# A change to a kernel

A Trainium2 kernel in raw Bass. Each change is traced through the code before it is run; then its result is given, and at the end why.

## The inputs

From the reference program:

~~~python
kernel_name = 'mk_metaformer_d4_conv_nhwc256_r4_ac9c43'
~~~

The reference program's inputs, by name, type and shape:

~~~text
x: float32 [8, 32, 32, 64]
L0_ffn_Wr: float32 [64, 8]
L0_ffn_br: float32 [8]
L0_ffn_ln_g: float32 [8, 64]
L0_ffn_ln_b: float32 [8, 64]
L0_ffn_W1: float32 [8, 64, 256]
L0_ffn_b1: float32 [8, 256]
L0_ffn_W2: float32 [8, 256, 64]
L0_ffn_b2: float32 [8, 64]
L1_conv_w1: float32 [1, 1, 64, 16]
L1_conv_b1: float32 [1, 1, 1, 16]
L1_conv_w2: float32 [3, 3, 64, 16]
L1_conv_b2: float32 [1, 1, 1, 16]
L1_conv_w3: float32 [1, 1, 64, 1]
L1_conv_b3: float32 [1, 1, 1, 1]
L1_ffn_Wr: float32 [64, 8]
L1_ffn_br: float32 [8]
L1_ffn_ln_g: float32 [8, 64]
L1_ffn_ln_b: float32 [8, 64]
L1_ffn_W1: float32 [8, 64, 256]
L1_ffn_b1: float32 [8, 256]
L1_ffn_W2: float32 [8, 256, 64]
L1_ffn_b2: float32 [8, 64]
L2_conv_z1: float32 [64, 16]
L2_conv_z2: float32 [144, 16]
L2_conv_z3: float32 [16, 64]
L2_conv_bn1_bias: float32 [16]
L2_conv_bn1_weight: float32 []
L2_conv_bn2_bias: float32 [16]
L2_conv_bn2_weight: float32 []
L2_conv_bn3_bias: float32 [64]
L2_conv_bn3_weight: float32 []
L2_ffn_router_w: float32 [8, 64]
L2_ffn_w1: float32 [8, 682, 64]
L2_ffn_w2: float32 [8, 64, 682]
L2_ffn_w3: float32 [8, 682, 64]
L3_conv_weights: float32 [32, 32, 32, 32, 2]
L3_conv_pct: float32 [32, 33, 32]
L3_conv_w: float32 [32]
L3_ffn_router_w: float32 [8, 64]
L3_ffn_w1: float32 [8, 682, 64]
L3_ffn_w2: float32 [8, 64, 682]
L3_ffn_w3: float32 [8, 682, 64]
~~~

## The kernel

This version passes the check below. Parts that the changes do not touch are left out, as marked.

~~~python
import math
from contextlib import ExitStack
import numpy as np
import concourse.bass as bass
from concourse import mybir
F32 = mybir.dt.float32
F32R = mybir.dt.float32r
I32 = mybir.dt.int32
ALU = mybir.AluOpType
ACT = mybir.ActivationFunctionType
AX = mybir.AxisListType
P = 128
BATCH, SIDE, CH = 8, 32, 64
B4, B2 = 4, 2
TILES = B2 * SIDE
GROUP = 4
GROUPS = TILES // GROUP
NTOK = GROUP * P
# ... lines 19 to 40 left out
def norm_vector(nc, dve, k, ch, squared, rooted, twice=False, into=None):
# ... lines 42 to 53 left out
    scale = k.rstd
    if twice:
# ... lines 56 to 60 left out
        scale = k.mean
# ... lines 62 to 81 left out
class TurnSems:
    def __init__(self, sem):
        self.split_hi, self.split, self.turned, self.kept = (
            sem(n) for n in ("split_hi", "split", "turned", "kept"))
# ... lines 86 to 94 left out
def turn_vector(nc, dve, k, s, columns, beside_pair=None):
    def take(g, slot):
        dve.wait_ge(s.multiplied, g + 1)
        product = k.small_ps[slot][:, 0:GROUP * 2 * columns].rearrange("p (t a n) -> p t n a", a=2, n=columns)
        nc.vector.tensor_reduce(k.R[:, bass.ds(g * GROUP, GROUP), :], product, AX.X, ALU.add).then_inc(s.taken, 1)
    def split(g, slot, first):
        tiles = k.normed[:, bass.ds(g * GROUP, GROUP), :]
        if not first:
            dve.wait_ge(s.turned, g - 1)
# ... lines 104 to 131 left out
def turn_tensor(nc, pe, k, s, keep, columns):
    def turn(g, slot, first):
# ... lines 134 to 142 left out
        last.then_inc(s.turned, 1)
    def product(g, slot, first):
# ... lines 145 to 162 left out
def turn_scalar(nc, act, k, s, keep, columns, before_pair=None):
    def step(g, slot, first):
        act.wait_ge(s.turned, g + 1)
        if keep:
            nc.scalar.copy(k.T[:, bass.ds(g * NTOK, NTOK)], k.turn_ps[slot][:, :]).then_inc(s.kept, 1)
        if columns:
            if not first:
                act.wait_ge(s.multiplied, g - 1)
            nc.scalar.copy(k.ring[:, slot, :], k.turn_ps[slot][:, :]).then_inc(s.ringed, 1)
# ... lines 172 to 186 left out
def norm_turn_vector(nc, dve, k, ch, s, columns, squared, rooted, twice=False):
# ... lines 188 to 197 left out
    def scale(q, beside=None):
# ... lines 199 to 230 left out
    scale(0, beside=2)
# ... lines 232 to 259 left out
class PlainSems:
    def __init__(self, sem):
        self.turned, self.kept, self.multiplied, self.small_loaded = (
            sem(n) for n in ("turned", "kept", "multiplied", "small_loaded"))
def plain_norm_vector(nc, dve, k, ch, squared, rooted, twice):
# ... lines 265 to 273 left out
    def scale(q, beside=None):
# ... lines 275 to 295 left out
    scale(0, beside=2)
    variance(1)
    scale(1, beside=3)
# ... lines 299 to 302 left out
def plain_turn_tensor(nc, pe, k, vec, s, columns, beside=None):
    def turn(g):
# ... lines 305 to 312 left out
        last.then_inc(s.turned, 1)
    def product(g):
# ... lines 315 to 330 left out
def plain_norm_turn_scalar(nc, act, k, vec, s, squared, rooted, eps, twice):
# ... lines 332 to 343 left out
    def keep(q):
        for g in range(q * SUPERS // QUARTERS, (q + 1) * SUPERS // QUARTERS):
            act.wait_ge(s.turned, g + 1)
            nc.scalar.copy(k.T[:, g * NTOK:(g + 1) * NTOK], k.turn_ps[g % 2][:, :]).then_inc(s.kept, 1)
# ... lines 348 to 362 left out
def logits_vector(nc, ch, k, twice):
    for half in (0, 1):
        product = k.small_ps[half][:, 0:TILES // 2 * E].rearrange("p (t e) -> p t e", e=E)
        L = k.R[:, half:TILES:2, :]
        if twice:
            scale = k.root2[:, half:TILES:2].unsqueeze(2).to_broadcast([P, TILES // 2, E])
            ch.link(nc.vector.tensor_tensor(L, product, scale, ALU.mult))
        else:
            ch.link(nc.vector.tensor_copy(L, product))
def gates_vector(nc, dve, k, ch, exped, add):
    choose_vector(nc, dve, k, ch, exped, add)
    W, F, shape = k.G, k.first, [P, TILES, E]
    for one, top in ((W, k.top1), (F, k.top2)):
        ch.link(nc.vector.tensor_tensor(one[:, :, :], one[:, :, :], top[:, :].unsqueeze(2).to_broadcast(shape),
                                        ALU.mult))
    ch.link(nc.vector.tensor_tensor(W[:, :, :], W[:, :, :], F[:, :, :], ALU.add))
def choose_vector(nc, dve, k, ch, exped, add):
    L, C, F, W = k.R, k.cum, k.first, k.G
    shape = [P, TILES, E]
    def wide(t):
        return t[:, :].unsqueeze(2).to_broadcast(shape)
    if k.router_bias is not None:
        ch.link(nc.vector.tensor_tensor(L[:, :, :], L[:, :, :],
                                        k.router_bias[:, :].unsqueeze(1).to_broadcast(shape), ALU.add))
# ... lines 387 to 416 left out
def moe_stage(nc, sem, k, name):
# ... lines 418 to 420 left out
    UNITS = 4
    dram = k.dram
    halves_of = [(half, slice(half * CH, (half + 1) * CH)) for half in (0, 1)]
    with ExitStack() as ctx:
        def sb(n, shape, dt=F32):
            return ctx.enter_context(nc.sbuf_tensor(f"{name}_{n}", shape, dt))
# ... lines 427 to 439 left out
        with ExitStack() as inner:
            def sbi(n, shape, dt=F32):
                return inner.enter_context(nc.sbuf_tensor(f"{name}_{n}", shape, dt))
            def psi(n, shape):
                return inner.enter_context(nc.psum_tensor(f"{name}_{n}", shape, F32))
            raw = sbi("raw", [P, E, hid])
            plain_memory(k, psi, E)
            bias_ps = psi("bias_ps", [P, 512])
# ... lines 448 to 500 left out
        with ExitStack() as inner:
            def sbi(n, shape, dt=F32):
                return inner.enter_context(nc.sbuf_tensor(f"{name}_{n}", shape, dt))
            def psi(n):
                return inner.enter_context(nc.psum_tensor(f"{name}_{n}", [P, NTOK], F32))
            HELD = 2 * UNITS
            up_ps = [psi(f"up_ps{i}") for i in range(UNITS)]
            y_ps = [psi(f"y_ps{i}") for i in (0, 1)]
            gate_ps, out_ps = psi("gate_ps"), psi("out_ps")
            hidden = sbi("hidden", [P, HELD, NTOK])
# ... lines 511 to 514 left out
            up_done, hidden_done, down_done = (sem(f"{name}_{n}") for n in ("up_done", "hidden_done", "down_done"))
# ... lines 516 to 521 left out
            def _(pe):
                def up_step(g, n, first):
                    p, c = divmod(n, chunks)
                    for j in range(UNITS):
                        half, (_, rows) = j // 2, halves_of[j % 2]
                        if not (first and n == 0):
                            pe.wait_ge(hidden_done, UNITS * (steps * g + n - 1) + j + 1)
                        nc.tensor.matmul(up_ps[j][:, :], up_w[rows, 2 * p + half, c * P:(c + 1) * P],
# ... lines 530 to 539 left out
                def down_step(g, n, first):
                    p, c = divmod(n, chunks)
                    pe.wait_ge(hidden_done, UNITS * (steps * g + n + 1))
                    if c == 0 and not (first and p == 0):
                        pe.wait_ge(y_gated, 2 * (PAIRS * g + p))
                    for th in (0, 1):
                        for half, rows in halves_of:
                            slot = n % 2 * UNITS + 2 * half + th
                            last = nc.tensor.matmul(y_ps[th][rows, :], down[:, 2 * p + half, c, :],
                                                    hidden[:, slot, :], start=(c == 0), stop=(c == chunks - 1))
                        last.then_inc(down_done, 1)
                def turn_back(g, first):
# ... lines 552 to 554 left out
                    for i in range(GROUP):
                        for th in (0, 1):
                            at = (2 * i + th) * CH
                            last = nc.tensor.matmul(out_ps[:, at:at + CH], total[:, th, i * P:(i + 1) * P],
                                                    k.fold[:, :], start=True, stop=True)
# ... lines 560 to 576 left out
            def _(act):
                def copy_gates(g, n, first):
# ... lines 579 to 582 left out
                    nc.scalar.copy(gates[:, p % 2, th, :], gate_ps[:, :]).then_inc(gates_copied, 1)
                def super_group(g, first):
                    for n in range(steps):
# ... lines 586 to 588 left out
                        for j in range(UNITS):
                            at = (2 * p + j // 2) * chunks + c
                            act.wait_ge(up_done, UNITS * (steps * g + n) + j + 1)
                            nc.scalar.activation(hidden[:, n % 2 * UNITS + j, :], up_ps[j][:, :], ACT.Gelu,
                                                 bias=b1[:, at:at + 1], scale=1.0).then_inc(hidden_done, 1)
# ... lines 594 to 598 left out
            def _(pool):
                def super_group(g, first):
                    for n in range(steps):
# ... lines 602 to 605 left out
                        nc.gpsimd.tensor_copy(spread[:, n % 2, :, :].rearrange("p t (a c) -> p t a c", a=2),
                                              cols.unsqueeze(3).to_broadcast([P, GROUP, 2, CH]))\
# ... lines 608 to 612 left out
            def _(dve):
                def gate(g, p, first):
                    for th in (0, 1):
                        dve.wait_ge(down_done, 2 * (steps * g + p * chunks + chunks - 1) + th + 1)
                        dve.wait_ge(gates_copied, steps * g + 2 * p + th + 1)
                        if p == 0 and not first:
                            dve.wait_ge(turned_back, g)
                        target = total[:, th, :] if p == 0 else gated[:, p % 2, th, :]
                        nc.vector.scalar_tensor_tensor(target, y_ps[th][:, :], b2[:, p:p + 1], gates[:, p % 2, th, :],
                                                       ALU.add, ALU.mult).then_inc(y_gated, 1)
                    if p > 0:
                        for th in (0, 1):
                            dve.wait_ge(y_gated, 2 * (PAIRS * g + p) + th + 1)
                            if p > 1:
                                dve.wait_ge(pair_added, 2 * ((PAIRS - 2) * g + p - 2) + th + 1)
                            nc.vector.tensor_tensor(total[:, th, :], total[:, th, :], gated[:, p % 2, th, :], ALU.add)\
                                .then_inc(y_summed if p == PAIRS - 1 else pair_added, 1)
                def add(g):
                    dve.wait_ge(turned_back, g + 1)
                    x = k.X[:, bass.ds(g * 2 * GROUP, 2 * GROUP), :]
                    nc.vector.tensor_tensor(x, out_ps[:, :].rearrange("p (t c) -> p t c", c=CH), x,
                                            ALU.add).then_inc(x_added, 1)
                def super_group(g, first):
                    if not first:
                        gate(g - 1, PAIRS - 1, False)
                    gate(g, 0, first)
                    if not first:
                        add(g - 1)
                    for p in range(1, PAIRS - 1):
                        gate(g, p, first)
# ... lines 643 to 646 left out
                gate(SUPERS - 1, PAIRS - 1, False)
                add(SUPERS - 1)
TOKENS = TILES * P
SUB = 2
BLOCK = SUB * P
HELD = 26
# ... lines 653 to 658 left out
REGION = tuple((t1 - t0) * P // BLOCK + 1 for t0, t1 in RANGES)
BLOCKS = tuple(2 * (t1 - t0) * P // BLOCK + SPARES for t0, t1 in RANGES)
# ... lines 661 to 663 left out
SLOT_BLOCKS = sum(BLOCKS)
PADS = 2 * E + 2 * SPARES
ROW = CH + 2
Y_ROWS = 2 * TOKENS + PADS * BLOCK
SIZE, CHUNKS = 114, 6
UP_COLS = SIZE * CHUNKS
WEIGHT_COLS = UP_COLS + CHUNKS * CH
CONSTS = {}
def const_columns():
    at = 0
    for n, width in (("order", E), ("tri", E * E), ("region", 2 * E), ("step", 2 * E), ("numbers", max(BLOCKS)),
                     ("token", TILES), ("pad_dest", PADS * SUB)):
# ... lines 676 to 682 left out
        self.L, self.marked, self.soft, self.G, self.F, self.S, self.place = (
            sb(n, [P, TILES, E]) for n in ("L", "marked", "soft", "G", "F", "S", "place"))
# ... lines 685 to 694 left out
def sparse_stage(nc, sem, k, name):
    dram = k.dram
    blocks_of_rows = k.slots.rearrange("(b p j) c -> b p j c", p=P, j=SUB)
    with ExitStack() as ctx:
        def sb(n, shape, dt=F32):
            return ctx.enter_context(nc.sbuf_tensor(f"{name}_{n}", shape, dt))
# ... lines 701 to 703 left out
        block_expert, block_place = sb("block_expert", [P, SLOT_BLOCKS], I32), sb("block_place", [P, SLOT_BLOCKS], I32)
        weights = sb("weights", [P, WEIGHTS, WEIGHT_COLS])
        pads = sb("pads", [P, PADS, SUB, ROW])
# ... lines 707 to 713 left out
        with ExitStack() as inner:
            def sbi(n, shape, dt=F32):
                return inner.enter_context(nc.sbuf_tensor(f"{name}_{n}", shape, dt))
            def psi(n, shape):
                return inner.enter_context(nc.psum_tensor(f"{name}_{n}", shape, F32))
            turn_ps = [psi(f"turn_ps{i}", [P, NTOK]) for i in (0, 1)]
            small_ps = [[psi(f"small_ps{h}{half}", [P, 512]) for half in (0, 1)] for h in (0, 1)]
            before_ps, all_ps = psi("before_ps", [P, 512]), psi("all_ps", [P, 512])
# ... lines 722 to 731 left out
            turned, kept, multiplied, placed, rows_set = (
                sem(f"{name}_{n}") for n in ("turned", "kept", "multiplied", "placed", "rows_set"))
            token, pad_dest = r.const("token"), r.const("pad_dest").rearrange("p (r j) -> p r j", j=SUB)
# ... lines 735 to 737 left out
            def _(dve):
                ch = Chain(dve, vec)
                k.at = ch.at
                def over_channels(t, n):
                    return t.unsqueeze(2).to_broadcast([P, n, CH])
# ... lines 743 to 752 left out
                def scale(i):
# ... lines 754 to 758 left out
                def choose(h):
# ... lines 760 to 764 left out
                    order = r.const("order").unsqueeze(1).to_broadcast([P, n, E])
                    def wide(t):
                        return t.unsqueeze(2).to_broadcast([P, n, E])
# ... lines 768 to 774 left out
                    for half in (0, 1):
                        product = small_ps[h][half][:, t0 // 2 * E:t1 // 2 * E].rearrange("p (t e) -> p t e", e=E)
                        ch.link(nc.vector.tensor_copy(r.L[:, t0 + half:t1:2, :], product))
# ... lines 778 to 818 left out
                def table(h):
# ... lines 820 to 822 left out
                    ch.link(nc.vector.tensor_scalar(r.count[:, :], r.count[:, :], 1.0 / BLOCK, None, ALU.mult))
                    ch.link(nc.vector.tensor_tensor(short, numbers[:, 0:m].unsqueeze(1).to_broadcast([P, E, m]),
                                                    r.count[:, :].unsqueeze(2).to_broadcast([P, E, m]), ALU.is_lt))
                    ch.link(nc.vector.tensor_reduce(r.blocks[:, :], short, AX.X, ALU.add))
                    square = r.wide[:, 0:E * E].rearrange("p (e f) -> p e f", e=E)
                    ch.link(nc.vector.tensor_tensor(square, r.const("tri").rearrange("p (e f) -> p e f", e=E),
                                                    r.blocks[:, :].unsqueeze(1).to_broadcast([P, E, E]), ALU.mult))
# ... lines 830 to 834 left out
                    ch.link(nc.vector.tensor_tensor(past, numbers[:, 0:nb].unsqueeze(1).to_broadcast([P, E, nb]),
                                                    r.starts[:, :].unsqueeze(2).to_broadcast([P, E, nb]), ALU.is_ge))
                    ch.link(nc.vector.tensor_tensor(weighed, past,
                                                    r.steps[:, :].unsqueeze(2).to_broadcast([P, E, nb]), ALU.mult))
# ... lines 839 to 849 left out
                scale(0)
                variance(1)
                scale(1)
# ... lines 853 to 864 left out
                scale(2)
# ... lines 866 to 869 left out
                scale(3)
# ... lines 871 to 876 left out
            def _(sp):
                for half in (0, 1):
                    sp.dma_start(router[half * CH:(half + 1) * CH, :], dram[f"{name}_router"])\
# ... lines 880 to 885 left out
                for h in (0, 1):
                    sp.wait_ge(vec, k.at[f"ends{h}"])
                    _, ends = nc.values_load_multi_w_load_instructions(
                        pad_slot[0:1, h, :], engines=(mybir.EngineType.SP,), min_val=0,
                        max_val=(ALL_BLOCKS - 1) * BLOCK,
                        skip_runtime_bounds_check_because="a region holds every token and a block more")
                    for e in range(E):
                        sp.dma_start(k.slots[bass.ds(ends[e], BLOCK), :].rearrange("(p j) c -> p (j c)", j=SUB),
# ... lines 894 to 896 left out
            def _(pe):
                def turn(g):
# ... lines 899 to 908 left out
                    last.then_inc(turned, 1)
                def product(h, g):
                    pe.wait_ge(kept, g + 1)
                    for i in range(GROUP):
                        pair = g * GROUP + i
                        for half in (0, 1):
                            rows_of = slice(half * CH, (half + 1) * CH)
                            last = nc.tensor.matmul(small_ps[h][half][:, pair * E:(pair + 1) * E],
# ... lines 917 to 930 left out
                for h in (0, 1):
                    turn(groups[h][0])
                    for g in groups[h]:
                        if g + 1 in groups[h]:
                            turn(g + 1)
                        product(h, g)
                    counts(h)
            @block.scalar
            def _(act):
# ... lines 940 to 943 left out
                def take_root(i):
                    t0, t1 = PARTS[i]
                    act.wait_ge(vec, k.at[f"var{i}"])
                    nc.scalar.activation(root[:, t0:t1], var[:, t0:t1], ACT.Sqrt, bias=k.eps_t[:, :], scale=1.0 / CH)\
                        .then_inc(rooted, 1)
                def keep(i):
                    t0, t1 = PARTS[i]
                    for g in range(t0 // (2 * GROUP), t1 // (2 * GROUP)):
                        act.wait_ge(turned, g + 1)
                        if g >= 2:
                            act.wait_ge(multiplied, g - 1)
                        nc.scalar.copy(ring[:, g % 2, :], turn_ps[g % 2][:, :]).then_inc(kept, 1)
                def lay_rows(i):
                    t0, t1 = PARTS[i]
                    act.wait_ge(vec, k.at[f"normed{i}"])
                    for c in (0, 1):
                        nc.scalar.copy(rows[c][:, t0:t1, 0:CH], k.D[:, t0:t1, :]).then_inc(rows_set, 1)
# ... lines 961 to 974 left out
                exponents(0)
                square(2)
                take_root(2)
                square(3)
                take_root(3)
                keep(2)
                keep(3)
                lay_rows(2)
                lay_rows(3)
                exponents(1)
            @block.gpsimd
            def _(pool):
                pool.wait_ge(rows_set, 4)
                for c in (0, 1):
                    pool.wait_ge(vec, k.at[f"slots0{c}"])
                    for tile in range(*RANGES[0]):
                        store_row(0, c, tile)
                pool.wait_ge(rows_set, 8)
        with ExitStack() as inner:
            def sbi(n, shape, dt=F32):
                return inner.enter_context(nc.sbuf_tensor(f"{name}_{n}", shape, dt))
# ... lines 996 to 1007 stand in the diff
            x_loaded = [sem(f"{name}_x_loaded{i}") for i in range(HELD)]
            w_loaded = [sem(f"{name}_w_loaded{i}") for i in range(WEIGHTS)]
            y_stored = [sem(f"{name}_y_stored{i}") for i in range(HELD)]
            first_back = sem(f"{name}_first_back")
            x_turned, x_copied, up_done, silu_done, hidden_done = (
                sem(f"{name}_{n}") for n in ("x_turned2", "x_copied", "up_done", "silu_done", "hidden_done"))
            down_done, y_kept, folded, y_ready = (
                sem(f"{name}_{n}") for n in ("down_done", "y_kept", "folded", "y_ready"))
            weights_of = dram[f"{name}_weights"]
            back = [source.rearrange("(p t) c -> p t c", p=P)
                    for source in (k.results[0:TOKENS, :], k.results[TOKENS:2 * TOKENS, :])]
            back_to = (k.D, second)
            TAIL = 6
            tail = [(SPLIT + i * (TILES - SPLIT) // TAIL, SPLIT + (i + 1) * (TILES - SPLIT) // TAIL)
                    for i in range(TAIL)]
            tail_back = [sem(f"{name}_tail_back{i}") for i in range(TAIL)]
            summed = [sem(f"{name}_summed{c}") for c in (0, 1)]
            X_LEAD = 2
            block = inner.enter_context(nc.Block())
            @block.sync
            def _(sp):
# ... lines 1029 to 1033 left out
                def load_x(place, b):
                    if b >= HELD:
                        sp.wait_ge(y_stored[b % HELD], 2 * 16 * (b // HELD))
# ... lines 1037 to 1039 left out
                    sp.dma_start(xin[:, b % HELD, :, :].rearrange("p j c -> p (j c)"),
                                 blocks_of_rows[bass.ds(place, 1), :, :, :].rearrange("b p j c -> p (b j c)"))\
                        .then_inc(x_loaded[b % HELD], 16)
# ... lines 1043 to 1053 left out
                for first in range(0, SLOT_BLOCKS, TURN):
                    experts = registers(block_expert, first, TURN)
                    places = registers(block_place, first + X_LEAD, min(TURN, SLOT_BLOCKS - first - X_LEAD))
                    for b in range(first, first + TURN):
                        load_weights(experts[b - first], b)
                        if b + X_LEAD < SLOT_BLOCKS:
                            load_x(places[b - first], b + X_LEAD)
                    if first + TURN == SLOT_BLOCKS - TURN:
                        for b in range(BLOCKS[0]):
                            sp.wait_ge(y_stored[b], 2 * 16)
                        for c in (0, 1):
                            sp.dma_start(back_to[c][:, 0:SPLIT, :], back[c][:, 0:SPLIT, :]).then_inc(first_back, 16)
                for b in range(HELD):
                    sp.wait_ge(y_stored[b], 2 * 16 * (SLOT_BLOCKS // HELD))
                for i, (t0, t1) in enumerate(tail):
                    for c in (0, 1):
                        sp.dma_start(back_to[c][:, t0:t1, :], back[c][:, t0:t1, :]).then_inc(tail_back[i], 16)
            @block.gpsimd
            def _(pool):
                for t in range(*RANGES[1]):
                    for c in (0, 1):
                        store_row(1, c, t)
                for b in range(SLOT_BLOCKS):
                    pool.wait_ge(y_ready, b + 1)
                    for j in range(SUB):
                        nc.gpsimd.indirect_dma_start(
                            k.results,
                            bass.IndirectOffsetOnAxis(xin[:, b % HELD, j, CH + 1:CH + 2].bitcast(I32), 0),
                            yout[:, b % HELD, j, :], None).then_inc(y_stored[b % HELD], 16)
# ... lines 1083 to 1111 stand in the diff
                    last.then_inc(down_done, 1)
                def fold(b):
                    pe.wait_ge(y_kept, b + 1)
                    if b > 0:
                        pe.wait_ge(y_ready, b)
                    for j in range(SUB):
                        last = nc.tensor.matmul(out_ps[:, j * CH:(j + 1) * CH],
                                                y_half[:, b % 2, j * P:(j + 1) * P], k.fold[:, :],
                                                start=True, stop=True)
                    last.then_inc(folded, 1)
                turn_x(0)
# ... lines 1123 to 1137 stand in the diff
            @block.scalar
# ... lines 1139 to 1187 stand in the diff
                        if c:
                            dve.wait_ge(summed[0], n + 1)
                        nc.vector.tensor_tensor(k.X[:, t0:t1, :], k.X[:, t0:t1, :], back_to[c][:, t0:t1, :], ALU.add)\
                            .then_inc(summed[c], 1)
                dve.wait_ge(first_back, 32)
                add(0, SPLIT)
                for i, (t0, t1) in enumerate(tail):
                    n = i + 1
                    dve.wait_ge(tail_back[i], 32)
                    add(t0, t1)
                dve.wait_ge(summed[1], TAIL + 1)
def dct_stage(nc, sem, k):
    QUADS = 4
    CG = CH // QUADS
    with ExitStack() as ctx:
        def sb(n, shape, dt=F32):
            return ctx.enter_context(nc.sbuf_tensor(f"dct_{n}", shape, dt))
        def psum(n):
            return ctx.enter_context(nc.psum_tensor(f"dct_{n}", [P, 4, P], F32))
        k.sq = sb("sq", [P, TILES, CH])
        k.mean, k.var, k.root, k.rstd = (sb(n, [P, TILES]) for n in ("mean", "var", "root", "rstd"))
        normed = sb("normed", [P, B2, CH, SIDE])
# ... lines 1210 to 1224 left out
        def copy(engine, wait, start):
            for j in range(start, 8, 2):
                wait(w_done, j + 1)
                b2, q = banks[j]
                engine(cols[:, b2, 4 * q:4 * q + 4, :], w_ps[j % 4][:, :, :]).then_inc(copied[start], 1)
# ... lines 1230 to 1242 left out
        def _(dve):
# ... lines 1244 to 1247 left out
            copy(nc.vector.tensor_copy, dve.wait_ge, 0)
# ... lines 1249 to 1253 left out
        def _(act):
            norm_scalar(nc, act, k, k.at, vec, squared, rooted, k.eps_c[:, :])
            copy(nc.scalar.copy, act.wait_ge, 1)
            move(nc.scalar.copy, act.wait_ge, 1)
# ... lines 1258 to 1277 left out
def sht_stage(nc, sem, k):
    M8, M4, L8, L4 = 8, 4, 8, 4
    RI = 2
# ... lines 1281 to 1283 left out
    with ExitStack() as ctx:
        def sb(n, shape, dt=F32):
            return ctx.enter_context(nc.sbuf_tensor(f"sht_{n}", shape, dt))
# ... lines 1287 to 1299 left out
        with ExitStack() as inner:
            def sbi(n, shape, dt=F32):
                return inner.enter_context(nc.sbuf_tensor(f"sht_{n}", shape, dt))
# ... lines 1303 to 1308 left out
            def _(sp):
                for half in (0, 1):
                    r = slice(half * CH, (half + 1) * CH)
# ... lines 1312 to 1345 left out
        with ExitStack() as inner:
            def sbi(n, shape, dt=F32):
                return inner.enter_context(nc.sbuf_tensor(f"sht_{n}", shape, dt))
# ... lines 1349 to 1396 left out
            def _(act):
                for m8 in range(M8 + 1):
                    if m8 < M8:
                        copy_spec(nc.scalar.copy, act.wait_ge, m8, (2, 3))
                    if m8 >= 1:
# ... lines 1402 to 1405 left out
                        nc.scalar.copy(mixed[:, n % 2, :, :], mixed_ps[n % 2][:, :, :]).then_inc(mixed_copied, 1)
# ... lines 1407 to 1438 left out
        with ExitStack() as inner:
            def sbi(n, shape, dt=F32):
                return inner.enter_context(nc.sbuf_tensor(f"sht_{n}", shape, dt))
            def psi(n, shape):
                return [inner.enter_context(nc.psum_tensor(f"sht_{n}{i}", shape, F32)) for i in (0, 1)]
            back = sbi("back", [P, MODES, B2, RI * SIDE])
            lat = sbi("lat", [P, B2, SIDE, RI, MODES])
            turned = sbi("modes", [P, 2, 4, P])
            lat_ps, turn_ps, out_ps = (psi("lat_ps", [P, 4, B2, RI, SIDE]), psi("modes_ps", [P, 4, P]),
                                       psi("out_ps", [P, 4, P]))
# ... lines 1449 to 1463 left out
            def _(pe):
# ... lines 1465 to 1483 left out
                def fourier(j):
# ... lines 1485 to 1487 left out
                    for i in range(4):
                        last = nc.tensor.matmul(out_ps[j % 2][:, i, :], turned[:, j % 2, i, :], inverse[:, :],
# ... lines 1490 to 1498 left out
            def _(act):
                for m8 in range(0, M8):
                    act.wait_ge(lat_done, m8 + 1)
                    for b2 in range(B2):
                        last = nc.scalar.copy(lat[:, b2, :, :, 4 * m8:4 * m8 + 4].rearrange("p o r m -> p m r o"),
                                              lat_ps[m8 % 2][:, :, b2])
                    last.then_inc(lat_copied, 1)
                for j in range(8):
# ... lines 1507 to 1509 left out
                    nc.scalar.copy(turned[:, j % 2], turn_ps[j % 2][:, :, :]).then_inc(modes_copied, 1)
            @block.vector
            def _(dve):
                for j in range(8):
                    dve.wait_ge(out_done, j + 1)
                    x = k.X[:, 8 * j:8 * j + 8, :].rearrange("p t c -> p (t c)")
                    nc.vector.tensor_tensor(x, out_ps[j % 2][:, :, :].rearrange("p a b -> p (a b)"), x, ALU.add)\
                        .then_inc(out_added, 1)
def dconv_stage(nc, sem, k):
# ... lines 1519 to 1521 left out
    with ExitStack() as ctx:
        def sb(n, shape, dt=F32):
            return ctx.enter_context(nc.sbuf_tensor(f"dc_{n}", shape, dt))
        k.T = sb("T", [P, TILES * P], F32R)
        T_im = k.T[:, :].rearrange("p (a h b w) -> p a h b w", a=B2, h=SIDE, b=B4)
        after = sb("after", [P, B2, SIDE, B4, SIDE])
# ... lines 1528 to 1539 left out
        with ExitStack() as inner:
            def sbi(n, shape, dt=F32):
                return inner.enter_context(nc.sbuf_tensor(f"dc_{n}", shape, dt))
# ... lines 1543 to 1586 left out
            def _(dve):
# ... lines 1588 to 1590 left out
                ch.link(nc.vector.tensor_copy(scan[:, 0, :], k.fold[:, :]))
                ch.link(nc.vector.memset(scan[:, 1, :], 0.0), "scan0")
                for i in range(STEPS):
                    dve.wait_ge(mapped, 2 * i + 1)
                    ch.link(nc.vector.tensor_copy(scan_t[:, :], map_ps[:, 0:P]), f"turned{i}")
# ... lines 1596 to 1599 left out
                for copy in (0, 1):
                    ch.link(nc.vector.tensor_copy(first[0][:, copy, :], scan[:, 0, :]))
                    ch.link(nc.vector.tensor_tensor(first[1][:, copy, :], scan[:, 0, :],
                                                    first[0][:, copy, :].bitcast(F32), ALU.subtract))
# ... lines 1604 to 1621 left out
            def _(pe):
                pe.wait_ge(loaded, N_LOADS * 16)
                for i in range(STEPS):
# ... lines 1625 to 1627 left out
                    pe.wait_ge(vec, k.at[f"turned{i}"])
# ... lines 1629 to 1641 left out
        with ExitStack() as inner:
            def sbi(n, shape, dt=F32):
                return inner.enter_context(nc.sbuf_tensor(f"dc_{n}", shape, dt))
# ... lines 1645 to 1658 left out
            def _(pool):
# ... lines 1660 to 1663 left out
                for g in range(STEPS - 1):
                    for j in (0, 1):
                        for edge, shape in ((fresh[j][g][:, 0:SIDE:SIDE - 1, :], [96, 2, PAD]),
                                            (fresh[j][g][:, 1:SIDE - 1, 0:PAD:PAD - 1], [96, SIDE - 2, 2])):
                            nc.gpsimd.tensor_copy(edge, nil[:, :].unsqueeze(2).to_broadcast(shape))\
# ... lines 1669 to 1722 left out
            def _(act):
                def put(out, in_, bias):
                    return nc.scalar.activation(out, in_, ACT.Relu, bias=bias, scale=1.0)
                act.wait_ge(bordered[0], 1)
                with act.Fori(0, B4) as i:
                    fill_before(act, put, 0, i)
                    for g in range(STEPS - 1):
                        for j in (0, 1):
                            act.wait_ge(parts_ready[j], (STEPS - 1) * i + g + 1)
                            centre = fresh[j][g][32:64, :, 1:SIDE + 1]
                            nc.scalar.copy(fresh[j][g][0:32, 1:SIDE, 1:SIDE + 1], centre[:, 0:SIDE - 1, :])
                            nc.scalar.copy(fresh[j][g][64:96, 0:SIDE - 1, 1:SIDE + 1], centre[:, 1:SIDE, :])\
# ... lines 1735 to 1758 left out
        with ExitStack() as inner:
            out_ps = [inner.enter_context(nc.psum_tensor(f"dc_out_ps{j}", [P, 8, CH], F32)) for j in (0, 1)]
# ... lines 1761 to 1763 left out
            def _(pe):
                for n in range(TILES // 8):
                    if n >= 2:
                        pe.wait_ge(added, n - 1)
                    for i in range(8):
                        b2, h = divmod(8 * n + i, SIDE)
                        last = nc.tensor.matmul(out_ps[n % 2][:, i, :], after[:, b2, h].rearrange("p b w -> p (b w)"),
# ... lines 1771 to 1773 left out
            def _(dve):
                for n in range(TILES // 8):
                    dve.wait_ge(done, n + 1)
                    x = k.X[:, 8 * n:8 * n + 8, :]
                    nc.vector.tensor_tensor(x, out_ps[n % 2][:, :, :], x, ALU.add).then_inc(added, 1)
# ... lines 1779 to 1791 left out
    def step(self, engine, issue, after=None):
# ... lines 1793 to 1842 left out
        self.tt(out, y, y, ALU.mult, after=[("vector", self.t.count["vector"])])
# ... lines 1844 to 1848 left out
        self.stt(b, y, 0.15, b, ALU.is_lt, ALU.mult, after=self.own())
        self.stt(out, a, 0.5, b, ALU.mult, ALU.add, after=self.own())
# ... lines 1851 to 1862 left out
        self.tt(n, n, p, ALU.mult, after=self.own())
# ... lines 1864 to 1868 left out
        self.rec(inverse, n, after=self.own())
        self.tt(factor, factor, inverse, ALU.mult, after=self.own())
# ... lines 1871 to 1880 left out
        self.tt(factor, factor, a, ALU.mult, after=self.own())
# ... lines 1882 to 1925 left out
        last = [start, start]
# ... lines 1927 to 1952 left out
        self.tt(sq, s, s, ALU.mult, after=self.own())
# ... lines 1954 to 1957 left out
        A, S = ALU.add, ALU.mult
# ... lines 1959 to 1983 left out
        self.act(a, a, ACT.Tanh, scale=0.5)
# ... lines 1985 to 2027 left out
        self.tt(bU, den, bY, S, after=own())
        self.stt(bU, ca, bm, bU, S, A, after=own())
        self.ts(n, bm, 2.0, S, -1.0, A, after=own())
        self.ts(al, bU, m2, S, -1.0, S, after=own())
        self.stt(al, mU, n, al, S, A, after=own())
        self.ts(be, mU, b2, S, after=own())
        self.tt(be, bU, be, ALU.subtract, after=own())
        self.tt(d, b2, m2, S, after=own())
        self.stt(d, bm, -2.0, d, S, A, after=own())
        self.ts(d, d, 1.0, A, TINY, ALU.max, after=own())
        self.rec(d, d, after=own())
        self.ts(d, d, 2.0, S, after=own())
        self.ts(al, al, d, S, after=own())
        self.ts(be, be, d, S, after=own())
# ... lines 2042 to 2046 left out
        self.tt(at, at, r_un, S, after=own())
        self.ts(at, at, ib, S, after=own())
        uL, bL, LL, f = r_un, self.tmp(), self.tmp(), self.tmp()
        self.tt(uL, ca, mU, S, after=own())
        self.tt(LL, den, y2, S, after=own())
        self.tt(f, ca, dx, S, after=own())
        self.tt(LL, LL, f, A, after=own())
        self.tt(LL, LL, den, S, after=own())
        self.tt(LL, LL, uL, A, after=own())
        self.tt(f, al, bU, S, after=own())
        self.stt(LL, f, 2.0, LL, S, A, after=own())
        self.tt(f, be, mU, S, after=own())
        self.stt(LL, f, 2.0, LL, S, A, after=own())
        self.ts(bL, al, b2, S, after=own())
        self.stt(bL, be, bm, bL, S, A, after=own())
        self.tt(f, al, bL, S, after=own())
        self.tt(LL, LL, f, A, after=own())
        self.ts(f, al, bm, S, after=own())
        self.stt(f, be, m2, f, S, A, after=own())
        self.tt(f, f, be, S, after=own())
        self.tt(LL, LL, f, A, after=own())
        self.ts(LL, LL, TINY, ALU.max, after=own())
        self.tt(bL, bL, bU, A, after=own())
        self.rec(e, ib, after=own())
        self.tt(ca_mu, ca, be, A, after=own())
# ... lines 2072 to 2074 left out
        self.act(be, mU, ACT.Tanh, scale=e)
        self.rec(f, mU, after=own())
        self.tt(at, at, f, S, after=own())
# ... lines 2078 to 2095 left out
        self.tt(w1, self.over_t(bias, c), self.over_c(al, c), S, after=own())
        self.tt(w2, self.over_t(mu, c), self.over_c(ca_mu, c), S, after=own())
        self.tt(w1, w1, w2, A, after=own())
        self.tt(Y, Y, w1, A, after=own())
        self.squares(y2, Y, w1)
        self.root(n_out, y2)
        self.ts(factor, y2, 0.0, S, 1.0, A, after=own())
# ... lines 2103 to 2109 left out
def hyper_stage(nc, sem, k):
    dram = k.dram
    K9 = 3 * 2 * (CMID + 1)
    with ExitStack() as ctx:
        def sb(n, shape, dt=F32):
            return ctx.enter_context(nc.sbuf_tensor(f"hyp_{n}", shape, dt))
        def psum(n, shape):
            return ctx.enter_context(nc.psum_tensor(f"hyp_{n}", shape, F32))
# ... lines 2118 to 2169 left out
        def _(pool):
# ... lines 2171 to 2177 left out
            nc.gpsimd.tensor_copy(shifted[:, :, :, :].rearrange("p a d n -> p (a d n)"),
                                  nil.to_broadcast([K9, 2 * 3 * NTOK])).then_inc(zeroed, 1)
# ... lines 2180 to 2257 left out
        def windows(me, eng, t):
            if me == "tensor":
# ... lines 2260 to 2268 left out
                def product(g):
# ... lines 2270 to 2286 left out
            if me == "scalar":
                for g in range(GROUPS):
# ... lines 2289 to 2292 left out
                    for dx in range(3):
                        dst = shifted[:, g % 2, dx, :].rearrange("p (r w) -> p r w", w=SIDE)
                        a, z = max(0, 1 - dx), min(SIDE, SIDE + 1 - dx)
                        nc.scalar.copy(dst[:, :, a:z], src[:, :, a + dx - 1:z + dx - 1]).then_inc(win_copied, 1)
# ... lines 2297 to 2346 left out
def program(nc, dram, scratch, slots, results, out):
    with ExitStack() as ctx:
        def sb(n, shape, dt=F32):
            return ctx.enter_context(nc.sbuf_tensor(n, shape, dt))
        def sem(n):
            return ctx.enter_context(nc.semaphore(n))
# ... lines 2353 to 2356 left out
        k.fold = sb("fold", [P, CH])
        k.eps_t, k.eps_c = sb("eps_t", [P, 1]), sb("eps_c", [P, 1])
        x_loaded, consts_set, stored = sem("x_loaded"), sem("consts_set"), sem("stored")
        with nc.Block() as block:
            @block.sync
            def _(sp):
                sp.dma_start(k.X[:, :, :], dram["x"]).then_inc(x_loaded, 16)
                sp.dma_start(k.ident[:, :], dram["ident"]).then_inc(x_loaded, 16)
                sp.dma_start(k.fold[:, :], dram["fold"]).then_inc(x_loaded, 16)
# ... lines 2366 to 2489 left out
~~~

## The check

Each version is built for the chip and then run in the instruction-level simulator with its race detector on. The run must end, and the outputs must be finite and agree with the reference within bounds. A version can fail by a data race, a semaphore race, a deadlock, NaN or inf, wrong values, a read of memory that it has not written, or a refusal by the build. The simulator fills memory that was never written with NaN and refuses most reads of bytes that still belong to an earlier tile. The race detector takes semaphore waits and drains, with what follows from them, as order. Queue order serves between TensorE's matmuls and transposes, except in the row-tile case below; on another engine it does not order a compute instruction's write after an earlier compute instruction's read, whatever the distance. It also counts as data races, when nothing orders them, two engines on one PSUM bank and 32-partition quadrant, reads included; two matmuls from different row tiles of one tiling mode into one bank and quadrant; and two Pool instructions in which different Q7 cores both read or both write the same 16 partitions, the cores being counted from each operand's start partition. A wait on an engine's compute instruction covers its earlier compute instructions. Most reads of SBUF or PSUM bytes last written under another tensor's name are refused, padding included.

## Change 1, to the kernel above

~~~diff
--- before.py
+++ after.py
@@ -996,12 +996,12 @@
             def psi(n):
                 return inner.enter_context(nc.psum_tensor(f"{name}_{n}", [P, 512], F32))
             PAIRS_C = CHUNKS // 2
-            up_ps = [[psi(f"up_ps{w}{i}") for i in (0, 1)] for w in (0, 1)]
-            x_ps, out_ps = psi("x_ps"), psi("out_ps")
-            y_ps = [psi(f"y_ps{i}") for i in (0, 1)]
+            up_ps = [[psi(f"up_ps{w}{c}") for c in range(PAIRS_C)] for w in (0, 1)]
+            y_ps, ends_ps = psi("y_ps"), psi("ends_ps")
+            x_ps, out_ps = ends_ps[0:CH, 0:BLOCK], ends_ps[:, BLOCK:BLOCK + SUB * CH]
             xin = sbi("xin", [P, HELD, SUB, ROW])
             turned = sbi("turned", [P, 2, BLOCK])
-            silu = sbi("silu", [P, 2, 2 * BLOCK])
+            silu = sbi("silu", [P, PAIRS_C, 2 * BLOCK])
             hidden = sbi("hidden", [P, 2, PAIRS_C, 2 * BLOCK])
             y_half = sbi("y_half", [P, 2, BLOCK])
             yout = sbi("yout", [P, HELD, SUB, CH])
@@ -1083,29 +1083,33 @@
             @block.tensor
             def _(pe):
                 def turn_x(b):
+                    if b >= 4:
+                        pe.wait_ge(y_ready, b - 3)
                     pe.wait_ge(x_loaded[b % HELD], 16 * (b // HELD + 1))
                     for j in range(SUB):
-                        last = nc.tensor.transpose(x_ps[0:CH, j * P:(j + 1) * P], xin[:, b % HELD, j, 0:CH],
+                        last = nc.tensor.transpose(x_ps[:, j * P:(j + 1) * P], xin[:, b % HELD, j, 0:CH],
                                                    k.ident[:, :])
                     last.then_inc(x_turned, 1)
                 def up(b, c):
                     n = PAIRS_C * b + c
-                    if n >= 2:
-                        pe.wait_ge(hidden_done, n - 1)
+                    if n >= PAIRS_C:
+                        pe.wait_ge(hidden_done, n - PAIRS_C + 1)
                     for chunk in (2 * c, 2 * c + 1):
                         for w in (0, 1):
                             rows_of = slice(w * CH, (w + 1) * CH)
-                            last = nc.tensor.matmul(up_ps[w][n % 2][0:SIZE,
-                                                                    chunk % 2 * BLOCK:(chunk % 2 + 1) * BLOCK],
+                            last = nc.tensor.matmul(up_ps[w][c][0:SIZE,
+                                                             chunk % 2 * BLOCK:(chunk % 2 + 1) * BLOCK],
                                                     weights[rows_of, b % WEIGHTS, chunk * SIZE:(chunk + 1) * SIZE],
                                                     turned[rows_of, b % 2, :], start=True, stop=True)
                     last.then_inc(up_done, 1)
                 def downs(b):
                     pe.wait_ge(hidden_done, PAIRS_C * (b + 1))
+                    if b > 0:
+                        pe.wait_ge(y_kept, b)
                     for c in range(CHUNKS):
                         half = c % 2
                         col = UP_COLS + c * CH
-                        last = nc.tensor.matmul(y_ps[b % 2][half * CH:(half + 1) * CH, 0:BLOCK],
+                        last = nc.tensor.matmul(y_ps[half * CH:(half + 1) * CH, 0:BLOCK],
                                                 weights[0:SIZE, b % WEIGHTS, col:col + CH],
                                                 hidden[0:SIZE, b % 2, c // 2, c % 2 * BLOCK:(c % 2 + 1) * BLOCK],
                                                 start=(c < 2), stop=(c >= CHUNKS - 2))
@@ -1123,15 +1127,14 @@
                 for b in range(SLOT_BLOCKS):
                     pe.wait_ge(x_copied, b + 1)
                     pe.wait_ge(w_loaded[b % WEIGHTS], 16 * (b // WEIGHTS + 1))
-                    up(b, 0)
-                    up(b, 1)
+                    for c in range(PAIRS_C):
+                        up(b, c)
                     if b + 1 < SLOT_BLOCKS:
                         turn_x(b + 1)
+                    if b >= 1:
+                        downs(b - 1)
                     if b >= 2:
                         fold(b - 2)
-                    up(b, 2)
-                    if b >= 1:
-                        downs(b - 1)
                 downs(SLOT_BLOCKS - 1)
                 fold(SLOT_BLOCKS - 2)
                 fold(SLOT_BLOCKS - 1)
@@ -1139,49 +1142,49 @@
             def _(act):
                 def copy_x(b):
                     act.wait_ge(x_turned, b + 1)
-                    nc.scalar.copy(turned[0:CH, b % 2, :], x_ps[0:CH, 0:BLOCK])
-                    nc.scalar.copy(turned[CH:P, b % 2, :], x_ps[0:CH, 0:BLOCK]).then_inc(x_copied, 1)
+                    nc.scalar.copy(turned[0:CH, b % 2, :], x_ps)
+                    nc.scalar.copy(turned[CH:P, b % 2, :], x_ps).then_inc(x_copied, 1)
+                def gate(b):
+                    act.wait_ge(folded, b + 1)
+                    if b >= HELD:
+                        act.wait_ge(y_stored[b % HELD], 2 * 16 * (b // HELD))
+                    for j in range(SUB):
+                        last = nc.scalar.activation(yout[:, b % HELD, j, :], out_ps[:, j * CH:(j + 1) * CH],
+                                                    ACT.Copy, scale=xin[:, b % HELD, j, CH:CH + 1])
+                    last.then_inc(y_ready, 1)
                 copy_x(0)
                 for b in range(SLOT_BLOCKS):
                     for c in range(PAIRS_C):
                         n = PAIRS_C * b + c
                         act.wait_ge(up_done, n + 1)
-                        if n >= 2:
-                            act.wait_ge(hidden_done, n - 1)
-                        nc.scalar.activation(silu[0:SIZE, n % 2, :], up_ps[0][n % 2][0:SIZE, :],
+                        if n >= PAIRS_C:
+                            act.wait_ge(hidden_done, n - PAIRS_C + 1)
+                        nc.scalar.activation(silu[0:SIZE, c, :], up_ps[0][c][0:SIZE, :],
                                              ACT.Silu).then_inc(silu_done, 1)
-                        if c == 1 and b + 1 < SLOT_BLOCKS:
-                            copy_x(b + 1)
+                    if b + 1 < SLOT_BLOCKS:
+                        copy_x(b + 1)
+                    if b >= 2:
+                        gate(b - 2)
+                gate(SLOT_BLOCKS - 2)
+                gate(SLOT_BLOCKS - 1)
             @block.vector
             def _(dve):
                 def keep_y(b):
                     dve.wait_ge(down_done, b + 1)
                     if b >= 2:
                         dve.wait_ge(folded, b - 1)
-                    nc.vector.tensor_copy(y_half[:, b % 2, :], y_ps[b % 2][:, 0:BLOCK]).then_inc(y_kept, 1)
-                def gate(b):
-                    dve.wait_ge(folded, b + 1)
-                    if b >= HELD:
-                        dve.wait_ge(y_stored[b % HELD], 2 * 16 * (b // HELD))
-                    product = out_ps[:, 0:SUB * CH].rearrange("p (j c) -> p j c", j=SUB)
-                    nc.vector.tensor_tensor(yout[:, b % HELD, :, :], product,
-                                            xin[:, b % HELD, :, CH].unsqueeze(2).to_broadcast([P, SUB, CH]),
-                                            ALU.mult).then_inc(y_ready, 1)
+                    nc.vector.tensor_copy(y_half[:, b % 2, :], y_ps[:, 0:BLOCK]).then_inc(y_kept, 1)
                 for b in range(SLOT_BLOCKS):
-                    if b >= 2:
-                        keep_y(b - 2)
                     for c in range(PAIRS_C):
                         n = PAIRS_C * b + c
                         dve.wait_ge(silu_done, n + 1)
                         if c == 0 and b >= 2:
                             dve.wait_ge(down_done, b - 1)
-                        nc.vector.tensor_tensor(hidden[0:SIZE, b % 2, c, :], silu[0:SIZE, n % 2, :],
-                                                up_ps[1][n % 2][0:SIZE, :], ALU.mult).then_inc(hidden_done, 1)
-                        if c == 1 and b >= 2:
-                            gate(b - 2)
-                for b in (SLOT_BLOCKS - 2, SLOT_BLOCKS - 1):
-                    keep_y(b)
-                    gate(b)
+                        nc.vector.tensor_tensor(hidden[0:SIZE, b % 2, c, :], silu[0:SIZE, c, :],
+                                                up_ps[1][c][0:SIZE, :], ALU.mult).then_inc(hidden_done, 1)
+                    if b >= 1:
+                        keep_y(b - 1)
+                keep_y(SLOT_BLOCKS - 1)
                 n = 0
                 def add(t0, t1):
                     for c in (0, 1):
~~~

### Trace

1. The diff, hunk by hunk.
- PSUM: `up_ps` grows from 2x2 to 2x3 tensors, `y_ps` becomes one tensor, and `x_ps` and `out_ps` become slices of one new tensor, `ends_ps`. `silu` goes from 2 to 3 slots.
- PE `turn_x`: a new wait on `y_ready` for b >= 4; the output slice is rewritten.
- PE `up`: the bank is indexed by c, and the wait becomes `hidden_done, n - PAIRS_C + 1`.
- PE `downs`: a new wait `y_kept, b`, with a single `y_ps`.
- PE loop: the order becomes up x3, `turn_x(b + 1)`, `downs(b - 1)`, `fold(b - 2)`.
- ACT: `gate` arrives as two activations with a pointer scale; silu slots go by c; `copy_x(b + 1)` follows the third silu, then `gate(b - 2)`.
- DVE: `gate` is gone, and `keep_y(b - 1)` follows the products of block b.

2. PSUM space. Each `psi` is `[P, 512]` fp32, which is 2 KiB and one bank. The count is 6 for `up_ps`, 1 for `y_ps` and 1 for `ends_ps`, giving 8 of 8. It fits. SBUF grows by one silu slot, 512 fp32 or 2 KiB per partition; the total cannot be formed from the printed lines, and the growth is small.

3. The `up_ps` banks. For n = 3 (b = 1, c = 0) PE waits `hidden_done >= 1`, the product of n = 0, which read `up_ps[1][0]`. That product waited `silu_done >= 1`, so ACT's read of `up_ps[0][0]` is covered too. At n = 10 the wait is `hidden_done >= 8`, covering n = 7, the previous user of c = 1. The silu slot has the same distance: ACT at n = 3 waits `hidden_done >= 1`. ACT reads `up_ps[0][c]` and DVE reads `up_ps[1][c]`, which are different banks. This closes.

4. Single `y_ps`. `downs(1)` waits `y_kept >= 1`, which is `keep_y(0)`; `downs(5)` waits `y_kept >= 5`, which is `keep_y(4)`. DVE reads the bank only after `down_done >= b + 1`. Are the start flags sound? c = 0 starts partitions 0-63 and c = 1 starts 64-127. These are different quadrants, and the Trainium skill's PSUM page bounds the zero region by bank and written quadrants. Neither clears the other. This closes.

5. The `hidden`, `turned` and `y_half` slots. The DVE product of block b at c = 0 waits `down_done >= b - 1`, so `downs(b - 2)` has read slot b % 2. `copy_x(b + 1)` overwrites the `turned` slot of block b - 1; ACT has already waited `up_done >= 3b + 3`, past those reads. `keep_y(2)` waits `folded >= 1`, so `fold(0)` has read slot 0. All three are ordered.

6. Deadlock check. PE trip b = 3: `turn_x(4)` waits `y_ready >= 1`, which is `gate(0)`. ACT reaches it in trip 2 after `copy_x(3)`, which needs `turn_x(3)`, already issued in PE trip 2; `gate(0)` needs `fold(0)`, also PE trip 2. `fold(0)` needs `keep_y(0)` from DVE trip 1, which needs `downs(0)` from PE trip 1. No cycle appears. At the end, `fold(SLOT_BLOCKS - 1)` waits `y_ready >= SLOT_BLOCKS - 1`, met by `gate(SLOT_BLOCKS - 2)`, whose fold precedes it. DVE's final `keep_y` needs the last `downs`, with no wait back on DVE. The loop drains.

7. The new `gate` operands. ScalarE may read PSUM, and its scale may be a `[128,1]` SBUF pointer per the Trainium skill on ScalarE. `xin[:, b % HELD, j, CH:CH + 1]` is such a column, loaded before `turn_x(b)`, which waited `x_loaded`; the fold chain carries that order to ACT. The second activation carries the increment, and a wait on it covers the first. `yout` reuse is held by `y_stored` for b >= HELD. The operands look legal.

8. The `ends_ps` bank, first direction: can `turn_x` write while `gate` reads? `turn_x(b + 1)` in trip b waits `y_ready >= b - 2`, so gates 0 to b - 3 have finished, and the latest fold already issued is `fold(b - 3)`. In trip 2, `turn_x(3)` precedes `fold(0)`, so no gate can be running. Also, `turn_x(b + 1)` follows `x_copied >= b + 1`, so `copy_x(b)` is over. This direction is ordered.

9. The same bank, other direction: can `fold` write while `copy_x` reads? In PE trip 2 the order is `x_copied >= 3`, up(2, 0..2), `turn_x(3)`, `downs(1)`, `fold(0)`. `turn_x(3)` raises `x_turned` to 4, which frees `copy_x(3)` on ACT after silu n = 8. `copy_x(3)` reads `ends_ps[0:64, 0:256]`.
The waits PE passes between `turn_x(3)` and the `fold(0)` writes are `hidden_done >= 6` and `y_kept >= 1` in `downs(1)`, then `y_kept >= 1` in `fold(0)`. `hidden_done` 6 comes from block 1. ACT issues silu n = 5 before that point and `copy_x(3)` only in trip 2. None follows `copy_x(3)`, whose increment takes `x_copied` to 4, awaited only at the start of trip 3.

10. Does the overlap share bank and quadrant? `fold(0)` writes `ends_ps[:, 256:384]`, partitions 0-127, in the same 2 KiB bank. `copy_x(3)` reads partitions 0-63, quadrants 0 and 1. Columns are disjoint, but the Trainium skill's PSUM page says disjoint columns of one bank and quadrant still collide. In mid-run, at trip 10, `fold(8)` waits `y_kept >= 9` and `y_ready >= 8`; `gate(7)` sits in ACT trip 9, before `copy_x(11)`. The pair `fold(8)` and `copy_x(11)` is equally unordered. In the last trip no `turn_x` is issued, so that trip is free of it.

11. Weighing. Banks fit, slots are ordered, no wait cycle shows, and `turn_x` against `gate` is held by its new wait. The missing order is `fold(b - 2)` against `copy_x(b + 1)` in the shared `ends_ps` bank, first at b = 2 and repeating nearly every block. The absence of order holds on every schedule. Values would stay distinct by column in the simulator, so the forecast is a reported PSUM bank conflict between PE's write and ACT's read.

Verdict before the run: it fails with a data race (chance of passing: 4 in 100).

### Result

The version failed with a data race.

~~~text
PsumBankConflict: PSUM bank conflict (core 0): Activation READ(ffn2_ends_ps) and the earlier PE WRITE(ffn2_ends_ps) both use PSUM bank 7, partitions 0-31, and nothing orders them: the earlier instruction is PE instruction #3054 and engine Activation is only synchronized with PE instructions through #3046.
Prior Instruction I-13617 :  PE Matmult out=[dt.float32@ffn2_ends_ps_set+320:[[512, 128], [1, 64]]] in=[dt.float32@fold_set:[[64, 128], [1, 64]], dt.float32@ffn2_y_half_set+128:[[512, 128], [1, 128]]] start_tensor_calc=True stop_tensor_calc=True tile_size=(128, 128) tile_position=(0, 0)  update:S[ffn2_folded]++1
Current Instruction I-16141 : ACT TensorCopy wait:S[ffn2_x_turned2]>=4 out=[dt.float32@ffn2_turned_set+256:[[512, 64], [1, 256]]] in=[dt.float32@ffn2_ends_ps_set:[[512, 64], [1, 256]]] 
~~~

## Trying a fix

Step 9 found this fault. PE #3054 is a `fold(0)` matmul writing `ffn2_ends_ps` from column 320; the Activation read waiting `ffn2_x_turned2` >= 4 is `copy_x(3)`. `fold(b)` must wait for `copy_x(b + 3)`, capped at `SLOT_BLOCKS`; there the shared bank and `ends_ps` can stay.

~~~diff
--- before.py
+++ after.py
@@ -1116,4 +1116,5 @@
                     last.then_inc(down_done, 1)
                 def fold(b):
+                    pe.wait_ge(x_copied, min(b + 4, SLOT_BLOCKS))
                     pe.wait_ge(y_kept, b + 1)
                     if b > 0:
~~~

Every `fold` now follows the last `copy_x` whose transpose precedes it, and `turn_x` already waits for the older gates. In trip b, ACT reaches `copy_x(b + 1)` before `gate(b - 2)`, needing only issued `up` and `turn_x` work, so no cycle forms. The cap keeps the last three folds at an attainable count. No space is added. The remaining risk is a hidden fault in the moved `gate` or in left-out lines. Chance of passing: 90 in 100.

The patched version passed the check.

The patched version passed the check, which confirms that ordering each fold behind the outstanding copy is enough there; it was not run on a chip. The wait cures the fault and gives up the overlap of `fold(b - 2)` with `copy_x(b + 1)`. The forecast's "needing only issued `up` and `turn_x` work" is too narrow: the silus before that copy also wait for `hidden_done`, raised by DVE's products of block b - 1. No cycle follows.

## Why change 1 failed

The rule, in the check and on the Trainium skill's PSUM page, is that two engines may not touch one bank and 32-partition quadrant unordered, even at disjoint columns. Before the change `x_ps` and `out_ps` were separate `[P, 512]` tensors of one bank each, so the fold and the copy never met. On a chip, overlapping accesses raise `PSUM_COLLISION` and can corrupt the read by that page; whether they overlap was not run.

The trace in hindsight. Steps 9 and 10 decided it, by listing the waits between the fold and the copy and by applying the bank and quadrant rule. Step 6 words one point wrongly: the last `downs` does wait on DVE, for `hidden_done` and for `y_kept >= SLOT_BLOCKS - 1`. DVE raises both before its final `keep_y`, so no cycle follows. Recounted and right: `hidden_done >= 6` and `y_kept >= 1` at b = 2, `y_kept >= 9` and `y_ready >= 8` for `fold(8)`, and 8 PSUM banks. Step 2 left the SBUF total open because its lines are left out; the patched version differs from the failing one only by a wait, so its build settles that the space suffices. Its pass also supports, in the simulator, the closings of steps 3 to 8 on slots, waits and operands. The trace named no second fault, and none showed.

To carry over. When two PSUM tensors are merged into one bank, check every pair of engines on the two slices in both directions: here the transpose was held against the gate, but `fold(b)` was not held against `copy_x(b + 3)`.
